# A change to a kernel

A Trainium2 kernel in raw Bass. Each change is traced through the code before it is run; then its result is given, and at the end why.

## The inputs

From the reference program:

~~~python
kernel_name = 'mk_gps_d2_gnn_r16_dc8b11'
~~~

The reference program's inputs, by name, type and shape:

~~~text
x: float32 [6250, 256]
src: int32 [106250]
dst: int32 [106250]
edge_attr_4: float32 [106250, 4]
edge_attr_8: float32 [106250, 8]
node_vec1: float32 [6250, 1]
L0_gnn_W: float32 [256, 256]
L0_gnn_att_src: float32 [4, 64]
L0_gnn_att_dst: float32 [4, 64]
L0_gnn_bias: float32 [256]
L0_mix_w_qkv: float32 [256, 768]
L0_mix_b_qkv: float32 [768]
L0_mix_kln_g: float32 [32]
L0_mix_kln_b: float32 [32]
L0_mix_vln_g: float32 [32]
L0_mix_vln_b: float32 [32]
L0_mix_w1: float32 [256, 256]
L0_mix_b1: float32 [256]
L0_mix_w2: float32 [256, 256]
L0_mix_b2: float32 [256]
L0_ffn_Wr: float32 [256, 8]
L0_ffn_br: float32 [8]
L0_ffn_W1: float32 [8, 256, 512]
L0_ffn_b1: float32 [8, 512]
L0_ffn_W2: float32 [8, 512, 256]
L0_ffn_b2: float32 [8, 256]
L0_ffn_gamma: float32 [256]
L0_ffn_beta: float32 [256]
L1_gnn_sc_w0: float32 [64, 64]
L1_gnn_sc_w1: float32 [64, 64]
L1_gnn_lin1_w0: float32 [64, 64]
L1_gnn_lin1_w1: float32 [64, 64]
L1_gnn_fc_w1: float32 [8, 64]
L1_gnn_fc_w2: float32 [64, 256]
L1_gnn_lin2_w00: float32 [64, 64]
L1_gnn_lin2_w01: float32 [64, 64]
L1_gnn_lin2_w10: float32 [64, 64]
L1_gnn_lin2_w11: float32 [64, 64]
L1_mix_Wqkv: float32 [1536, 256]
L1_mix_Wout: float32 [256, 512]
L1_mix_bout: float32 [256]
L1_ffn_attention_mask: float32 [8, 1, 1, 256]
L1_ffn_wr: float32 [256, 1]
L1_ffn_br: float32 [1]
L1_ffn_w1: float32 [256, 1024]
L1_ffn_b1: float32 [1024]
L1_ffn_w2: float32 [1024, 256]
L1_ffn_b2: float32 [256]
~~~

## The kernel

This version passes the check below. Parts that the changes do not touch are left out, as marked.

~~~python
from contextlib import ExitStack, contextmanager
import concourse.bass as bass
from concourse import mybir
F32 = mybir.dt.float32
I32 = mybir.dt.int32
BF16 = mybir.dt.bfloat16
U32 = mybir.dt.uint32
U16 = mybir.dt.uint16
ALU = mybir.AluOpType
ACT = mybir.ActivationFunctionType
AX = mybir.AxisListType
N = 6250
C = 256
R = 125
# ... lines 15 to 18 left out
P = 128
GT = 5
GE = P * GT
FULL = E // GE
GROUPS = FULL + 1
TAIL = (E - FULL * GE) // GT
ETILES = GROUPS * GT
SLOTS = 6
AHEAD = 3
W = 64
# ... lines 29 to 32 left out
H0, D0 = 4, 64
# ... lines 34 to 72 left out
def blocks(eng, body):
    for u in range(SLOTS):
        body(u, u, u, u, None)
    with eng.Fori(1, CHUNKS + 1) as k:
        for r in range(SLOTS):
            body(k * SLOTS + r, r, SLOTS, SLOTS * CHUNKS + SLOTS - 1, k)
    for u in range(SLOTS * (CHUNKS + 1), GROUPS):
        body(u, u % SLOTS, u, u, None)
# ... lines 81 to 115 left out
        last = nc.vector.tensor_scalar(xn[:, t, :], x[:, t, :], rn[:, t, 0:1], rn[:, t, 1:2], ALU.mult, ALU.add)
    return last
def front0(env, acc, den, iota, adst_all):
    nc, a, sem, ident, ones, stats = (env[k] for k in ("nc", "a", "sem", "ident", "ones", "stats"))
# ... lines 120 to 123 left out
    with ExitStack() as ctx:
        sb = lambda n, s, d=F32: ctx.enter_context(nc.sbuf_tensor("f0_" + n, s, d))
        pb = lambda n, s: ctx.enter_context(nc.psum_tensor("f0_" + n, s, F32))
# ... lines 127 to 142 left out
        grow, sp_ = sb("grow", [1, GROUPS]), sb("sp", [1, GROUPS])
# ... lines 144 to 146 left out
        pT, pH, pR = pb("pT", [128, 2, 512]), pb("pH", [128, 2, 512]), pb("pR", [P, 512])
# ... lines 148 to 155 left out
        with nc.Block() as block:
# ... lines 157 to 234 left out
            def _(v):
                def fold():
                    v.wait_ge(s_w, 48)
                    for i in range(2):
# ... lines 239 to 241 left out
                        for k in range(2):
                            nc.vector.tensor_reduce(wga[:, k, C + 4 * i:C + 4 * i + 4],
                                                    tmp[:, k, :].rearrange("p (h c) -> p h c", h=H0), AX.X, ALU.add)
# ... lines 245 to 247 left out
                def floats():
# ... lines 249 to 255 left out
                    for i, op in enumerate((ALU.min, ALU.max)):
                        nc.vector.tensor_reduce(gm[:, :, i], stf[:, :, :], AX.X, op)
                        nc.vector.tensor_reduce(gmt[:, i:i + 1], tailF[:, :], AX.X, op)
                    v.drain()
                    for i in range(2):
                        for b in range(NB):
                            last = nc.vector.tensor_scalar(gdiag[:, i, b, :], ident[0:QB, 0:QB], gm[:, b, i:i + 1], None, ALU.mult)
                    last.then_inc(s_mm, 1)
                def relative():
# ... lines 265 to 267 left out
                    nc.vector.tensor_copy(grow[:, :], pR[0:1, 0:GROUPS])
                    nc.vector.tensor_copy(baseI[:, 0:GROUPS], pR[0:1, 0:GROUPS])
                    v.drain()
                    nc.vector.tensor_tensor(out=sp_[:, :], in0=pR[0:1, GROUPS:2 * GROUPS], in1=grow[:, :], op=ALU.subtract)
                    v.drain()
                    nc.vector.tensor_reduce(spanI[:, :], sp_[:, :], AX.X, ALU.max)
                    nc.vector.tensor_tensor(out=dstRel[:, 0:ETILES].rearrange("p (g j) -> p g j", j=GT),
                                            in0=dstT[:, :].rearrange("p (g j) -> p g j", j=GT),
                                            in1=pR[:, 0:GROUPS].unsqueeze(2).broadcast_to([P, GROUPS, GT]), op=ALU.subtract)
# ... lines 277 to 356 left out
            def _(pe):
                def transposes(u, s, lo):
# ... lines 359 to 361 left out
                    for k in range(2):
                        for t in range(2):
                            last = nc.tensor.transpose(pT[:, s, k * CH + t * R:k * CH + t * R + R],
                                                       xn[:, s, t, 128 * k:128 * k + 128], ident[0:R, 0:R])
# ... lines 366 to 375 left out
                def ranges():
                    pe.wait_ge(s_mm, 1)
                    for i in range(2):
                        to = pR[:, GROUPS * i:GROUPS * i + GROUPS]
                        nc.tensor.matmul(to[:, 0:FULL], ones[0:QB, :], gdiag[:, i, :, :].rearrange("q b n -> q (b n)"),
                                         start=True, stop=True)
                        last = nc.tensor.matmul(to[:, FULL:GROUPS], ones[0:1, :], gmt[:, i:i + 1], start=True, stop=True)
# ... lines 383 to 411 left out
        out=out, in0=iota.unsqueeze(1).broadcast_to([P, GT, W]),
        in1=env["dstRel"][:, bass.ds(g * GT, GT)].unsqueeze(2).broadcast_to([P, GT, W]), op=ALU.is_equal)
def component_columns(t, k, h):
    n = 2 * k + h
    return t[:, 0:64] if n == 0 else t[:, 63 + n:252 + n + 1:3]
def edges0(env, acc, den, pI, adst_all):
    nc, a, sem, ident, ones = (env[k] for k in ("nc", "a", "sem", "ident", "ones"))
    srcI, baseI, g0, g0b = env["srcI"], env["baseI"], env["g0"], env["g0b"]
    pself = env["pself"]
    HD = 32
    LATE = SLOTS * (CHUNKS + 1)
    KEYS = [LATE + i for i in (2, 3, 6, 7, 8, 9)]
    with ExitStack() as ctx:
        sb = lambda n, s, d=F32: ctx.enter_context(nc.sbuf_tensor("e0_" + n, s, d))
        pb = lambda n, s: ctx.enter_context(nc.psum_tensor("e0_" + n, s, F32))
        ix = sb("ix", [P, SLOTS, GT], I32)
        rows = sb("rows", [P, SLOTS, GT, TAB0])
        dw = sb("dw", [W, SLOTS, 3 * H0], BF16)
        identB = sb("identB", [128, 128], BF16)
        oh = sb("oh", [P, SLOTS, GT, W], BF16)
        ohT = sb("ohT", [W, 2, GT, P], BF16)
        ee = sb("ee", [P, 6, GT, H0])
        lg = sb("lg", [P, GT, H0])
        p = sb("p", [P, 3, GT, H0])
        pp = sb("pp", [P, 3, GT, D0], BF16)
        left = sb("left", [P, GT, H0])
        ohp = sb("ohp", [P, 3, GT, H0, W])
        wkv = env["wkv0"][:, :].rearrange("p (k n) -> p k n", k=3)
        xk = sb("xk", [128, 2, CH])
        sq = sb("sq", [R, 2 * C])
        kvb = sb("kvb", [R, 2 * C])
        ss, sd, ri = (sb(n, [R, 2, 16]) for n in ("ss", "sd", "ri"))
        kvn = sb("kvn", [R, 2, 4, 129])
        epst = sb("epst", [128, 1])
        pT = ctx.enter_context(nc.psum_tensor("e0_pT", [128, 1024], BF16))
        pE = pb("pE", [P, 512])
        pU = pb("pU", [128, 2, 512])
        pKV, pS = pb("pKV", [128, 512]), pb("pS", [128, 512])
        iota = pI[:, 0:W]
        eq = pI[:, W:W + GT * W].rearrange("p (j n) -> p j n", n=W)
        s_row = env["s_rows"][0:GT]
        s_dw = [sem(f"e0_dw{i}") for i in range(SLOTS)]
        s_ix, s_oh, s_T, s_ohT, s_E, s_lg, s_ed, s_p, s_ohp, s_acc, s_add = (
            sem("e0_" + n) for n in ("ix", "oh", "T", "ohT", "E", "logits", "exponents", "p", "weighted", "acc", "added"))
        s_xk, s_kv, s_sq, s_ss, s_sd, s_kvn, s_ks = (
            sem("kv_" + n) for n in ("x", "products", "squares", "sums", "deviations", "normalized", "added"))
        s_eq = sem("e0_equal")
        s_qw, s_wq, s_ld = sem("kv_weights"), sem("kv_prepared"), sem("ahead_inputs")
        s_bp, s_kvb, s_pb = sem("kv_bias_product"), sem("kv_bias_copied"), sem("kv_bias_placed")
        wqkv = sb("wqkv", [128, 3, 3 * C])
        cm = sb("cm", [128, 3, 8])
        amax, am1, amr, amb = sb("amax", [R, H0]), sb("am1", [H0, 1]), sb("amr", [1, H0]), sb("amb", [128, H0])
        dtab, g_ = sb("dtab", [R, TILES, H0]), sb("g_", [R, TILES, H0])
        w1 = sb("w1", [128, 2, C])
        b1c, bqc, gv = (sb(n, [128, 2]) for n in ("b1c", "bqc", "gv"))
        gk = sb("gk", [128, 2, HD])
        wk1 = env["wk1"][:, :].rearrange("p (b n) -> p b n", b=2)
        turned1 = sb("turned1", [128, 2, 512])
        centre = sb("centre", [128, 128])
        ksum, sv = sb("ksum", [128, 2]), sb("sv", [128, 2])
        wqT = env["wkv0"][:, 0:2 * C].rearrange("p (g n) -> p g n", g=2)
        wq = env["wkv0"][:, 2 * C:4 * C].rearrange("p (k n) -> p k n", k=2)
        m1 = wqkv[:, 0, 0:2 * C].rearrange("p (g n) -> p g n", g=2)
        kdiag, dcol = (wqkv[:, 1, C * i:C * i + C].rearrange("p (g n) -> p g n", g=2) for i in range(2))
        sA, kvT = (wqkv[:, 2, C * i:C * i + C].rearrange("p (g n) -> p g n", g=2) for i in range(2))
        s_fw = sem("fold_weights")
        s_f = {k: sem("fold_" + k) for k in ("wq", "qt", "qtc", "kd", "d", "dc", "kvT", "m", "mc", "g", "gc")}
        blank = sb("blank", [8 * T1, T1 // 2 * P])
        s_blank, s_zd, s_ew, s_kw, s_wo, s_t1, s_tc1 = (
            sem("ahead_" + n) for n in ("blank", "zeros", "weights", "key_weights", "out_weights", "turned", "copied"))
        s_td1 = [sem(f"ahead_stored{i}") for i in range(2)]
        s_am, s_amT, s_am1, s_amr, s_amrc, s_amb, s_gb = (
            sem("tab_" + n) for n in ("max", "T", "max1", "row", "row_copied", "broadcast", "self"))
        def one_pass():
            with nc.Block() as block:
                @block.gpsimd
                def _(pool):
                    def step(g, s, lo, hi, k):
                        at = ix[:, s, :] if k is not None else srcI[:, g * GT:g * GT + GT]
                        if k is not None:
                            pool.wait_ge(s_ix, g - SLOTS + 1)
                        if lo >= SLOTS:
                            hold(pool, s_acc, g - SLOTS + 1)
                        for j in range(GT):
# ... lines 496 to 498 left out
                            nc.gpsimd.indirect_dma_start(
                                out=rows[:, s, j, :], out_offset=None, in_=env["tab0"],
                                in_offset=bass.IndirectOffsetOnAxis(ap=at[:, j:j + 1], axis=0))\
# ... lines 502 to 504 left out
                def _(sp):
# ... lines 506 to 561 left out
                    def ahead(lo, hi):
                        if lo == SLOTS - 1:
# ... lines 564 to 573 left out
                        if lo == GROUPS - 1:
# ... lines 575 to 578 left out
                    def step(g, s, lo, hi, k):
# ... lines 580 to 582 left out
                        if lo >= SLOTS:
                            sp.wait_ge(s_E, g - SLOTS + 1)
                        sp.dma_start(dw[:, s, :], env["dst_tab"][bass.ds(base, W), :]).then_inc(s_dw[s], 16)
# ... lines 586 to 591 left out
                def _(act):
                    def turn(g, s, lo):
# ... lines 594 to 596 left out
                        nc.scalar.copy(ohT[:, s % 2, :, :],
# ... lines 598 to 608 left out
                    def step(g, s, lo, hi, k):
# ... lines 610 to 616 left out
                        if hi <= GROUPS - 3:
                            turn(g + 2, (s + 2) % SLOTS, lo + 2)
                        if k is not None and s in (0, 3):
                            act.wait_ge(s_kvb, 1)
                            hold(act, s_kvn, 2 * k + s // 3)
                            nc.scalar.copy(pKV[0:R, :], kvb[:, :]).then_inc(s_pb, 1)
                        if lo >= 3:
                            hold(act, s_acc, g - 2)
                        hold(act, s_ed, g + 1)
                        nc.scalar.activation(p[:, s % 3, :, :], ee[:, 4 + s % 2, :, :], ACT.Exp)
                        if hi < LATE:
                            nc.scalar.copy(ix[:, s, :], srcI[:, bass.ds((g + SLOTS) * GT, GT)]).then_inc(s_ix, 1)
                        nc.scalar.activation(pp[:, s % 3, :, 0:H0], ee[:, 4 + s % 2, :, :], ACT.Exp).then_inc(s_p, 1)
                        if k is not None and s in (1, 4):
                            hold(act, s_kv, 2 * k + 1 + s // 4)
                            nc.scalar.activation(sq[:, :], pKV[0:R, :], ACT.Square).then_inc(s_sq, 1)
                        if k is not None and s in (2, 5):
                            t = s // 5
                            hold(act, s_ss, 2 * k - 1 + t)
                            nc.scalar.activation(sd[:, t, :], ss[:, t, :], ACT.Sqrt, bias=epst[0:R, :], scale=1.0 / HD)\
                              .then_inc(s_sd, 1)
                        if lo == SLOTS - 1:
                            act.wait_ge(s_bp, 1)
                            nc.scalar.copy(kvb[:, :], pKV[0:R, :]).then_inc(s_kvb, 1)
                    blocks(act, step)
                @block.vector
                def _(v):
                    def bounds():
                        nc.vector.tensor_copy(identB[:, :], ident[:, :])
                        nc.vector.tensor_copy(env["den_parts"][:, :], ident[0:3 * H0, 0:H0])
                        v.drain()
                        for i in (1, 2):
                            nc.vector.tensor_tensor(out=env["den_parts"][:, :], in0=env["den_parts"][:, :],
                                                    in1=ident[0:3 * H0, H0 * i:H0 * i + H0], op=ALU.add)
                            v.drain()
                        nc.vector.tensor_reduce(amax[:, :], adst_all[:, :, 0:H0].rearrange("p t c -> p c t"), AX.X, ALU.max)\
                          .then_inc(s_am, 1)
                        hots(0, 0, 0)
                        v.wait_ge(s_amT, 1)
                        nc.vector.tensor_reduce(am1[:, :], pE[0:H0, 0:R], AX.X, ALU.max).then_inc(s_am1, 1)
                        hots(1, 1, 1)
                        v.wait_ge(s_amr, 1)
                        nc.vector.tensor_copy(amr[:, :], pE[0:1, 128:128 + H0]).then_inc(s_amrc, 1)
                        v.wait_ge(s_amb, 1)
                        nc.vector.tensor_copy(amb[:, :], pE[:, 256:256 + H0]).then_inc(s_amrc, 1)
                        v.drain()
                    def selves():
                        nc.vector.tensor_tensor(out=g_[:, :, :], in0=adst_all[:, :, 0:4], in1=adst_all[:, :, 4:8],
                                                op=ALU.add)
                        nc.vector.tensor_tensor(out=dtab[:, :, :], in0=adst_all[:, :, 4:8],
                                                in1=amb[0:R, :].unsqueeze(1).broadcast_to([R, TILES, H0]), op=ALU.add)
                        v.drain()
                        nc.vector.scalar_tensor_tensor(out=pself[:, :, :], in0=g_[:, :, :], scalar=0.2, in1=g_[:, :, :],
                                                       op0=ALU.mult, op1=ALU.max)
                        nc.vector.scalar_tensor_tensor(out=dtab[:, :, :], in0=dtab[:, :, :], scalar=0.2, in1=dtab[:, :, :],
                                                       op0=ALU.mult, op1=ALU.max)
                        v.drain()
                        nc.vector.tensor_tensor(out=g_[:, :, :], in0=pself[:, :, :], in1=dtab[:, :, :], op=ALU.subtract)
                        v.drain().then_inc(s_gb, 1)
                    def centered():
                        nc.vector.memset(pp[:, :, :, :], 0.0)
                        nc.vector.memset(epst[:, :], EPS)
                        nc.vector.memset(blank[:, :], 0.0).then_inc(s_blank, 1)
                        nc.vector.scalar_tensor_tensor(out=centre[:, :], in0=env["mask1"][:, :], scalar=-1.0 / 64,
                                                       in1=ident[:, :], op0=ALU.mult, op1=ALU.add)
                        v.wait_ge(s_qw, 32)
                        for s in (1, 2):
                            src = wqkv[:, :, :].rearrange("p k (h s d) -> p k h s d", s=3, d=HD)[:, :, :, s, :]
                            dst = wkv[:, :, (s - 1) * C:s * C].rearrange("p k (h d) -> p k h d", d=HD)
                            nc.vector.tensor_reduce(cm[:, :, :], src, AX.X, ALU.add)
                            v.drain()
                            nc.vector.tensor_scalar(cm[:, :, :], cm[:, :, :], -1.0 / HD, None, ALU.mult)
                            v.drain()
                            for k in range(3):
                                nc.vector.tensor_tensor(out=dst[:, k, :, :], in0=src[:, k, :, :],
                                                        in1=cm[:, k, :].unsqueeze(2).broadcast_to([128, 8, HD]), op=ALU.add)
                            v.drain()
                        v.drain().then_inc(s_wq, 1)
                    def hots(g, s, lo):
                        if lo >= SLOTS:
                            v.wait_ge(s_acc, g - SLOTS + 1)
                        one_hots(nc, env, iota, oh[:, s, :, :], g).then_inc(s_oh, 1)
                    def add(g, s):
                        base = v.value_load(baseI[0:1, bass.ds(g, 1)], min_val=0, max_val=N)
                        v.wait_ge(s_acc, g + 1)
                        for q in range(2):
                            w = acc[D0 * q:D0 * (q + 1), :, bass.ds(base, W)]
                            part = pU[D0 * q:D0 * (q + 1), s % 2, 0:4 * W].rearrange("p (k h n) -> p k h n", k=2, h=2)
                            nc.vector.tensor_tensor(out=w, in0=w, in1=part[:, :, q, :], op=ALU.add)
                        w = den[:, bass.ds(base, W)]
                        nc.vector.tensor_tensor(out=w, in0=w, in1=pU[0:3 * H0, s % 2, 4 * W:5 * W], op=ALU.add)\
                          .then_inc(s_add, 1)
                    def part(g, s, i):
                        if i == 0:
                            v.wait_ge(s_p, g + 1)
                            nc.vector.tensor_tensor(out=left[:, :, :], in0=p[:, s % 3, :, :], in1=pp[:, s % 3, :, 0:H0],
                                                    op=ALU.subtract)
                        elif i == 1:
                            nc.vector.tensor_copy(pp[:, s % 3, :, H0:2 * H0], left[:, :, :])
                        else:
                            nc.vector.tensor_tensor(out=pp[:, s % 3, :, 2 * H0:3 * H0], in0=left[:, :, :],
                                                    in1=pp[:, s % 3, :, H0:2 * H0], op=ALU.subtract)
                    def exponents(g, s, lo):
                        for j in range(GT):
                            v.wait_ge(s_row[j], 16 * (g + 1))
                        if lo >= 1:
# ... lines 723 to 729 stand in the diff
                        v.drain()
                        nc.vector.tensor_tensor(out=ee[:, 0, :, :], in0=rows[:, s, :, C:C + H0], in1=lg[:, :, :], op=ALU.add)
                        nc.vector.tensor_tensor(out=ee[:, 1, :, :], in0=lg[:, :, :],
                                                in1=amb[:, :].unsqueeze(1).broadcast_to([P, GT, H0]), op=ALU.add)
                        if lo >= 1:
                            part(g - 1, s - 1, 1)
                        v.drain()
                        nc.vector.scalar_tensor_tensor(out=ee[:, 2:4, :, :], in0=ee[:, 0:2, :, :], scalar=0.2,
                                                       in1=ee[:, 0:2, :, :], op0=ALU.mult, op1=ALU.max)
                        if lo >= 1:
                            part(g - 1, s - 1, 2)
                        v.drain()
                        nc.vector.tensor_tensor(out=ee[:, 0, :, :], in0=ee[:, 2, :, :], in1=ee[:, 3, :, :], op=ALU.subtract)
                        v.drain()
                        if lo >= 2:
                            v.wait_ge(s_p, g - 1)
                        nc.vector.tensor_scalar(ee[:, 4 + s % 2, :, :], ee[:, 0, :, :], 0.0, None, ALU.min)\
                          .then_inc(s_ed, 1)
                    def weighted(g, s, lo):
                        v.wait_ge(s_p, g + 1)
                        v.wait_ge(s_eq, g + 1)
                        nc.vector.tensor_tensor(
                            out=ohp[:, s % 3, :, :, :], in0=eq.unsqueeze(2).broadcast_to([P, GT, H0, W]),
                            in1=p[:, s % 3, :, :].unsqueeze(3).broadcast_to([P, GT, H0, W]), op=ALU.mult)\
                          .then_inc(s_ohp, 1)
                    def fold_queries():
                        v.wait_ge(s_kv, 2 + 2 * CHUNKS)
                        for k in range(2):
                            last = nc.vector.tensor_copy(
                                wq[:, k, :].rearrange("p (h d) -> p h d", d=HD),
                                wqkv[:, k, :].rearrange("p (h s d) -> p h s d", s=3, d=HD)[:, :, 0, :])
                        last.then_inc(s_f["wq"], 1)
                    def fold_rows():
# ... lines 763 to 767 left out
                        for g in range(2):
                            last = nc.vector.tensor_scalar(kdiag[:, g, :], ident[:, :], ksum[:, g:g + 1], None, ALU.mult)
# ... lines 770 to 803 left out
                    def step(g, s, lo, hi, k):
# ... lines 805 to 814 left out
                        if hi <= GROUPS - 3:
                            hots(g + 2, (s + 2) % SLOTS, lo + 2)
# ... lines 817 to 823 left out
                        if lo >= 1:
                            weighted(g - 1, (s - 1) % SLOTS, lo - 1)
                        if k is not None and s in (1, 4):
                            v.wait_ge(s_sq, 2 * k - 1 + s // 4)
                            nc.vector.tensor_reduce(ss[:, s // 4, :], sq[:, :].rearrange("p (g d) -> p g d", d=HD), AX.X,
# ... lines 829 to 846 left out
                        if lo == LATE + 5:
                            fold_out()
                        if lo == hi and lo in KEYS:
                            n = KEYS.index(lo)
                            v.wait_ge(s_t1, n + 1)
                            if n >= 2:
                                v.wait_ge(s_td1[n % 2], 16 * (n // 2))
                            nc.vector.tensor_copy(turned1[:, n % 2, :], pKV[:, :]).then_inc(s_tc1, 1)
                            if n < 2:
                                fold_affine(n)
                        if lo == GROUPS - 1:
                            v.wait_ge(s_ohp, g)
                            one_hots(nc, env, iota, eq, g).then_inc(s_eq, 1)
                            for i in range(3):
                                part(g, s, i)
                                v.drain()
                            weighted(g, s, lo)
                            for i in (2, 1, 0):
                                v.drain()
                                add(g - i, s + i)
                            v.drain()
                    blocks(v, step)
                @block.tensor
                def _(pe):
                    def turn(g, s, lo):
                        if lo >= 1:
                            pe.wait_ge(s_ohT, g)
                        hold(pe, s_oh, g + 1)
                        for j in range(GT):
                            last = nc.tensor.transpose(pT[0:W, P * j:P * (j + 1)], oh[:, s, j, :], identB[:, :])
                        last.then_inc(s_T, 1)
# ... lines 878 to 887 stand in the diff
                        pe.wait_ge(s_ohp, g + 1)
                        if lo >= 2:
                            pe.wait_ge(s_add, g - 1)
                        for j in range(GT):
                            for k in range(2):
                                nc.tensor.matmul(pU[:, s % 2, 2 * W * k:2 * W * (k + 1)], rows[:, s, j, 128 * k:128 * k + 128],
                                                 ohp[:, s % 3, j, 2 * k:2 * k + 2, :], start=j + k == 0, stop=j == GT - 1,
                                                 skip_group_check=True)
                        for j in range(GT):
                            last = nc.tensor.matmul(pU[0:D0, s % 2, 4 * W:5 * W], pp[:, s % 3, j, :], oh[:, s, j, :],
                                                    start=False, stop=j == GT - 1, skip_group_check=True)
                        last.then_inc(s_acc, 1)
                    def products(t):
                        for i in range(2):
                            last = nc.tensor.matmul(pKV[0:R, :], xk[:, i, t * R:t * R + R], wkv[:, i, :], start=False,
                                                    stop=i == 1, skip_group_check=True)
                        last.then_inc(s_kv, 1)
                    def key_weights(n):
                        if n == 0:
                            pe.wait_ge(s_kw, 32)
                            pe.wait_ge(s_f["dc"], 1)
                        elif n == 2:
                            pe.wait_ge(s_f["gc"], 1)
                        else:
                            pe.wait_ge(s_tc1, n)
                        if n == 4:
                            pe.wait_ge(s_wo, 16)
                        for i in range(4):
                            to = pKV[:, 128 * i:128 * i + 128]
                            if n < 4:
                                for h in range(2):
# ... lines 919 to 921 left out
                            else:
                                f = 512 * (i % 2) + 128 * (2 * (n - 4) + i // 2)
                                last = nc.tensor.transpose(to, wk1[:, 0, f:f + 128], ident[:, :])
                        last.then_inc(s_t1, 1)
                    def gram(k, t, n):
# ... lines 927 to 930 left out
                        for q in range(2):
                            last = nc.tensor.matmul(pS[:, 258 + q:259 + q], kvn[:, t, q, 0:128], ones[0:R, 0:1],
                                                    start=False, stop=False, skip_group_check=True)
                        last.then_inc(s_ks, 1)
                    def fold(n):
                        pg = pKV[:, :].rearrange("p (g n) -> p g n", g=2)
                        if n == 0:
                            pe.wait_ge(s_f["wq"], 1)
                            for g in range(2):
                                for k in range(2):
                                    last = nc.tensor.transpose(pg[:, g, 128 * k:128 * k + 128],
                                                               wq[:, k, 128 * g:128 * g + 128], ident[:, :])
                            last.then_inc(s_f["qt"], 1)
                        if n == 1:
                            pe.wait_ge(s_f["qtc"], 1)
                            pe.wait_ge(s_f["kd"], 1)
                            for g in range(2):
                                last = nc.tensor.matmul(pKV[:, 128 * g:128 * g + 128], ones[:, :], kdiag[:, g, :], start=True,
                                                        stop=True)
                            last.then_inc(s_f["d"], 1)
                        if n == 4:
                            pe.wait_ge(s_f["kvT"], 2)
                            pe.wait_ge(s_tc1, 2)
                            pe.wait_ge(s_fw, 16 * 20)
                            for g in range(2):
                                last = nc.tensor.matmul(pg[:, g, :], kvT[:, g, :], w1[:, g, :], start=True, stop=True)
                            last.then_inc(s_f["m"], 1)
                        if n == 5:
                            pe.wait_ge(s_f["mc"], 1)
                            for k in range(2):
                                for g in range(2):
                                    nc.tensor.matmul(pg[:, k, :], wqT[:, g, 128 * k:128 * k + 128], m1[:, g, :],
                                                     start=g == 0, stop=g == 1)
                            for f in range(2):
                                for g in range(2):
                                    last = nc.tensor.matmul(pS[:, 300 + f:301 + f], m1[:, g, 128 * f:128 * f + 128], bqc[:, g:g + 1],
                                                            start=g == 0, stop=g == 1)
                            last.then_inc(s_f["g"], 1)
                    def step(g, s, lo, hi, k):
                        if lo == 0:
                            nc.tensor.matmul(pS[:, 0:260], env["zeros"][0:1, :],
                                             env["zeros"][0:1, 0:65].unsqueeze(1).broadcast_to([1, 4, 65]), start=True,
                                             stop=False, skip_group_check=True).then_inc(s_kv, 1)
                            nc.tensor.matmul(pKV[:, :], env["zeros"][0:1, :],
                                             env["zeros"][0:1, :].unsqueeze(1).broadcast_to([1, 4, 128]), start=True,
                                             stop=True).then_inc(s_kv, 1)
                            pe.wait_ge(s_am, 1)
                            nc.tensor.transpose(pE[0:H0, 0:R], amax[:, :], ident[0:R, 0:R]).then_inc(s_amT, 1)
                            turn(0, 0, 0)
                            pe.wait_ge(s_am1, 1)
                            nc.tensor.transpose(pE[0:1, 128:128 + H0], am1[:, :], ident[0:H0, 0:H0]).then_inc(s_amr, 1)
                            pe.wait_ge(s_amrc, 1)
                            nc.tensor.matmul(pE[:, 256:256 + H0], ones[0:1, :], amr[:, :], start=True, stop=True)\
                              .then_inc(s_amb, 1)
# ... lines 985 to 996 stand in the diff
                              .then_inc(s_bp, 1)
                        if k is not None and s == 0:
                            gram(k, 1, 0)
                            pe.wait_ge(s_xk, 16 * k)
                            pe.wait_ge(s_pb, 2 * k - 1)
                            products(0)
                        if k is not None and s == 3:
                            gram(k, 0, 1)
                            pe.wait_ge(s_pb, 2 * k)
                            products(1)
                        if lo == LATE:
                            gram(CHUNKS + 1, 1, 0)
                        if LATE <= lo <= LATE + 5:
                            fold(lo - LATE)
                        if lo == hi and lo in KEYS:
                            key_weights(KEYS.index(lo))
                        if lo == GROUPS - 1:
                            sums(g - 1, (s - 1) % SLOTS, lo - 1)
                            sums(g, s, lo)
                    blocks(pe, step)
        window_loop(env, iota, one_pass, s_row, GROUPS,
                    s_dw + [s_ix, s_oh, s_eq, s_T, s_ohT, s_E, s_lg, s_ed, s_p, s_ohp, s_acc, s_add,
                            s_xk, s_kv, s_sq, s_ss, s_sd, s_kvn, s_ks, s_qw, s_wq, s_bp, s_kvb, s_pb,
                            s_am, s_amT, s_am1, s_amr, s_amrc, s_amb, s_gb,
                            s_blank, s_zd, s_ew, s_kw, s_wo, s_t1, s_tc1, s_ld, s_fw] + s_td1 + list(s_f.values()),
                    W, GROUPS)
def row_bc(ap, parts):
    return ap.rearrange("(o n) -> o n", o=1).broadcast_to([parts, ap.shape[0]])
def first_inputs(env):
    a, b = env["wk1"], env["wkv0"]
    return [tuple(t[0:n, i:i + 2 * w].rearrange("p (t c) -> p t c", t=2) for t, n, i, w in (
        (a, R, C * 2 * s, C), ((a, b)[s], R, 4 * C * (1 - s), TAB0), ((a, b)[s], 128, (4 * C) * (1 - s) + 2 * TAB0, CH)))
        for s in range(2)]
def back0(env, acc, den):
    nc, a, sem, ident, ones, stats = (env[k] for k in ("nc", "a", "sem", "ident", "ones", "stats"))
# ... lines 1032 to 1034 left out
    with ExitStack() as ctx:
        sb = lambda n, s, d=F32: ctx.enter_context(nc.sbuf_tensor("b0_" + n, s, d))
        pb = lambda n, s: ctx.enter_context(nc.psum_tensor("b0_" + n, s, F32))
# ... lines 1038 to 1056 left out
        pU, pH, pO, pT = (pb("pU", [R, 2, 512]), pb("pH", [128, 2, 512]), pb("pO", [R, 2, 512]), pb("pT", [128, 512]))
# ... lines 1058 to 1070 left out
        with nc.Block() as block:
# ... lines 1072 to 1098 left out
            def _(act):
# ... lines 1100 to 1141 left out
                def step(u, r, lo, hi):
                    s, n = r % 2, (r + 1) % 4
                    if lo == 0:
                        for i in range(2):
                            pick(i, i, i)
                        nc.scalar.activation(warm[:, :], ones[0:1, 0:1], ACT.Gelu)
# ... lines 1148 to 1173 left out
            def _(v):
# ... lines 1175 to 1188 left out
                def step(u, q, lo, hi):
                    s = q % 2
                    if lo == 0:
# ... lines 1192 to 1195 left out
                        nc.vector.tensor_copy(ones3[:, :], ones[0:3, 0:R])
# ... lines 1197 to 1206 left out
                        nc.vector.tensor_scalar(crow[:, 3, :], cpart[:, 0, :], ident[0:3, 0:1], None, ALU.mult)
                        v.drain()
                        nc.vector.scalar_tensor_tensor(out=crow[:, 0, :], in0=cpart[:, 1, :], scalar=ident[0:3, 1:2],
                                                       in1=crow[:, 3, :], op0=ALU.mult, op1=ALU.add)
                        v.drain()
                        for t in range(2):
                            nc.vector.scalar_tensor_tensor(out=crow3[:, t, :], in0=cpart[:, 2, :], scalar=ident[0:3, 2:3],
# ... lines 1214 to 1260 left out
            def _(pe):
                def front(u, q, s, lo):
# ... lines 1263 to 1265 left out
                    for t in range(2):
                        for k in range(2):
                            nc.tensor.transpose(pU[:, s, t * C + 128 * k:t * C + 128 * k + 128],
                                                us[:, s, k, t * R:t * R + R], ident[:, :])
# ... lines 1270 to 1283 left out
                def turn(u, s, lo):
# ... lines 1285 to 1287 left out
                    for k in range(2):
                        for t in range(2):
                            last = nc.tensor.transpose(pT[:, k * CH + t * R:k * CH + t * R + R],
                                                       xn1[:, s, t, 128 * k:128 * k + 128], ident[0:R, 0:R])
# ... lines 1292 to 1315 left out
def ffn0(env, z):
    nc, a, sem, ident, ones, stats = (env[k] for k in ("nc", "a", "sem", "ident", "ones", "stats"))
# ... lines 1318 to 1320 left out
    with ExitStack() as ctx:
        sb = lambda n, s, d=F32: ctx.enter_context(nc.sbuf_tensor("m_" + n, s, d))
        pb = lambda n, s: ctx.enter_context(nc.psum_tensor("m_" + n, s, F32))
# ... lines 1324 to 1328 left out
        lg = sb("lg", [1, 8, E8])
# ... lines 1330 to 1344 left out
        pH, pO, pT = pb("pH", [128, NF // 2, 512]), pb("pO", [R, 512]), pb("pT", [128, 512])
        st = z[0:QB1, 2, 0:NB * GE1].bitcast(I32).rearrange("q (b e) -> q b e", b=NB)
        gm = sb("gm", [QB1, 2, NB, SUB])
        at = [0]
        def part(parts, n):
            at[0] += n
            return z[0:parts, 3, at[0] - n:at[0]]
# ... lines 1352 to 1361 left out
        pY = pb("pY", [R, 512])
# ... lines 1363 to 1368 left out
        s_b1, s_w2, s_ws, s_l, s_act, s_l2, s_e, s_wb = (
            sem("m_" + n) for n in ("biases1", "weights2", "scaled", "logits", "exp", "l2", "experts", "wB"))
# ... lines 1371 to 1375 left out
        with nc.Block() as block:
# ... lines 1377 to 1473 left out
            def _(act):
                for n, (i, w) in enumerate(((1, E8), (3, E8), (6, 2))):
                    act.wait_ge(s_l2, n + 1)
                    nc.scalar.activation(lg[:, i, 0:w], lg[:, i, 0:w], ACT.Exp).then_inc(s_act, 1)
                nc.scalar.activation(lg[:, 7, 0:1], ones[0:1, 0:1], ACT.Gelu)
# ... lines 1479 to 1536 left out
            def _(v):
                ts, tt = nc.vector.tensor_scalar, nc.vector.tensor_tensor
                v.wait_ge(s_l, 1)
                nc.vector.scalar_tensor_tensor(out=lg[:, 0, :], in0=pO[0:1, 0:E8], scalar=1.0 / N, in1=br[:, :],
                                               op0=ALU.mult, op1=ALU.add)
                v.drain()
                def softmax(src, dst, n, w, m):
                    nc.vector.tensor_reduce(sm[:, m:m + 1], lg[:, src, 0:w], AX.X, ALU.max)
                    v.drain()
                    ts(lg[:, dst, 0:w], lg[:, src, 0:w], sm[:, m:m + 1], None, ALU.subtract).then_inc(s_l2, 1)
                    v.wait_ge(s_act, n + 1)
                    nc.vector.tensor_reduce(sm[:, m + 1:m + 2], lg[:, dst, 0:w], AX.X, ALU.add)
# ... lines 1549 to 1552 left out
                ts(lg[:, 1, :], lg[:, 1, :], sm[:, 1:2], None, ALU.mult)
                v.drain()
                ts(lg[:, 2, :], lg[:, 1, :], float(N) / CAPACITY, None, ALU.mult)
                v.drain()
                nc.vector.reciprocal(lg[:, 2, :], lg[:, 2, :])
                v.drain()
                ts(lg[:, 2, :], lg[:, 2, :], 1.0, None, ALU.min)
                v.drain()
                tt(out=lg[:, 4, :], in0=lg[:, 1, :], in1=lg[:, 2, :], op=ALU.mult)
                v.drain()
                softmax(4, 3, 1, E8, 2)
                ts(lg[:, 3, :], lg[:, 3, :], sm[:, 3:4], None, ALU.mult)
                v.drain()
                nc.vector.max(lg[:, 5, :], lg[:, 3, :])
                v.drain()
                nc.vector.max_index(ei[:, :], lg[:, 5, :], lg[:, 3, :])
                v.drain().then_inc(s_e, 1)
                softmax(5, 6, 2, 2, 4)
                ts(sm[:, 6:8], lg[:, 6, 0:2], sm[:, 5:6], None, ALU.mult)
                v.drain().then_inc(s_wb, 1)
                def extremes():
# ... lines 1574 to 1577 left out
                    for i, op in enumerate((ALU.min, ALU.max)):
                        for b in range(NB):
                            nc.vector.tensor_reduce(gm[:, i, b, :], stf[:, b, :].rearrange("q (s e) -> q s e", s=SUB), AX.X, op)
                    v.drain().then_inc(s_mm, 1)
                def relative():
# ... lines 1583 to 1589 left out
                    nc.vector.tensor_reduce(env["spanI"][:, :], sp_[:, :], AX.X, ALU.max)
# ... lines 1591 to 1674 left out
            def _(pe):
# ... lines 1676 to 1679 left out
                nc.tensor.matmul(pT[:, 0:2], ones[0:1, :], sm[0:1, 6:8], start=True, stop=True).then_inc(s_l, 1)
# ... lines 1681 to 1704 left out
                def turn(u, s, lo):
# ... lines 1706 to 1708 left out
                    for k in range(2):
                        for t in range(2):
                            last = nc.tensor.transpose(pT[:, k * CH + t * R:k * CH + t * R + R],
                                                       xn2[:, s, t, 128 * k:128 * k + 128], ident[0:R, 0:R])
# ... lines 1713 to 1741 left out
def edges1(env, z):
    nc, a, sem, ident = (env[k] for k in ("nc", "a", "sem", "ident"))
# ... lines 1744 to 1747 left out
    with ExitStack() as ctx:
        sb = lambda n, s, d=F32: ctx.enter_context(nc.sbuf_tensor("e1_" + n, s, d))
        pb = lambda n, s: ctx.enter_context(nc.psum_tensor("e1_" + n, s, F32))
# ... lines 1751 to 1766 left out
        pH = pb("pH", [128, 512])
        pT = pH[0:8 * T1, P * PAIRS:P * (PAIRS + 1)]
        pW, pU, pKV, pS = pb("pW", [P, 4, 512]), pb("pU", [128, 512]), pb("pKV", [128, 512]), pb("pS", [128, 512])
# ... lines 1770 to 1791 left out
        def one_pass():
            with nc.Block() as block:
                @block.gpsimd
                def _(pool):
                    def step(g, r, lo, hi, c):
                        at = ix[:, r, :] if lo < hi else srcI[:, g * T1:g * T1 + T1]
# ... lines 1798 to 1801 left out
                        for j in range(T1):
# ... lines 1803 to 1807 left out
                            nc.gpsimd.indirect_dma_start(
                                out=rows[:, r % PER, j, :], out_offset=None, in_=env["tab1"],
                                in_offset=bass.IndirectOffsetOnAxis(ap=at[:, j:j + 1], axis=0))\
# ... lines 1811 to 1843 left out
                def _(act):
# ... lines 1845 to 1882 left out
                    def step(g, r, lo, hi, c):
                        q = r % PER
                        if lo == 0:
                            nc.scalar.activation(ta[0:1, 0:1], env["ones"][0:1, 0:1], ACT.Silu)
# ... lines 1887 to 1998 left out
                def _(pe):
                    def front(g, s, lo, c):
# ... lines 2001 to 2003 left out
                        nc.tensor.transpose(pT, edges[:, s, 0:8 * T1], ident[:, :])\
# ... lines 2005 to 2040 left out
                    def flip(g):
                        pe.wait_ge(s_us, g + 1)
                        for k in range(4):
                            last = nc.tensor.transpose(pU[:, QW * k:QW * k + QW], us[:, 128 * k:128 * k + 128],
                                                       ident[0:QW, 0:QW])
# ... lines 2046 to 2127 left out
def back1(env, z):
    nc, a, sem, ident, stats, attr = (env[k] for k in ("nc", "a", "sem", "ident", "stats", "attr"))
# ... lines 2130 to 2132 left out
    with ExitStack() as ctx:
        sb = lambda n, s, d=F32: ctx.enter_context(nc.sbuf_tensor("b1_" + n, s, d))
        pb = lambda n, s: ctx.enter_context(nc.psum_tensor("b1_" + n, s, F32))
# ... lines 2136 to 2146 left out
        pA, pB = pb("pA", [R, 2, 512]), pb("pB", [R, 2, 512])
# ... lines 2148 to 2156 left out
        with nc.Block() as block:
# ... lines 2158 to 2230 left out
            def _(v):
                def weigh(u, s):
# ... lines 2233 to 2236 left out
                    nc.vector.tensor_reduce(wsel[:, bass.ds(u * 2, 2)], pr[:, :, :], AX.X, ALU.add)
# ... lines 2238 to 2292 left out
def ffn1(env):
    nc, a, sem, ident, ones, wsel = (env[k] for k in ("nc", "a", "sem", "ident", "ones", "wsel"))
# ... lines 2295 to 2303 left out
    with ExitStack() as ctx:
        sb = lambda n, s, d=F32: ctx.enter_context(nc.sbuf_tensor("o_" + n, s, d))
        pb = lambda n, s: ctx.enter_context(nc.psum_tensor("o_" + n, s, F32))
# ... lines 2307 to 2310 left out
        onesB, before, beforeB = sb("onesB", [R, R], BF16), sb("before", [R, 2, R]), sb("beforeB", [R, 2, R], BF16)
# ... lines 2312 to 2324 left out
        both = sb("both", [R, 2, TILES], BF16)
# ... lines 2326 to 2347 left out
        pH, pO, pS = pb("pH", [128, NF // 2, 512]), pb("pO", [R, 2, 512]), pb("pS", [128, 512])
        pT = pb("pT", [128, 512])
# ... lines 2350 to 2355 left out
        def select(v):
# ... lines 2357 to 2378 left out
            for n in range(ROUNDS):
# ... lines 2380 to 2384 left out
                with nc.allow_low_precision(reason="counts up to 50"):
                    nc.vector.tensor_reduce(cnt[:, :], cmp_[:, :, :], AX.X, ALU.add)
# ... lines 2387 to 2463 left out
        with nc.Block() as block:
# ... lines 2465 to 2530 left out
            def _(act):
                nc.scalar.copy(onesB[:, :], ones[0:R, 0:R]).then_inc(s_cast, 1)
# ... lines 2533 to 2535 left out
                nc.scalar.activation(warm[:, :], ones[0:1, 0:1], ACT.Gelu_apprx_tanh)
# ... lines 2537 to 2563 left out
            def _(pe):
# ... lines 2565 to 2592 left out
                def turn(u):
# ... lines 2594 to 2596 left out
                    for k in range(2):
                        for t in range(tiles(u)):
                            last = nc.tensor.transpose(pT[:, k * CH + t * R:k * CH + t * R + R],
                                                       xg[:, u % 4, t, 128 * k:128 * k + 128], ident[0:R, 0:R])
# ... lines 2601 to 2631 left out
            def _(v):
                select(v)
                v.wait_ge(s_w, 64)
                for u in range(UNITS):
# ... lines 2636 to 2640 left out
                    nc.vector.tensor_reduce(dot[:, 0:n], pr[:, 0:n, :], AX.X, ALU.add)
# ... lines 2642 to 2673 left out
def gps_kernel(nc, a, out):
# ... lines 2675 to 2678 left out
    with nc.allow_non_contiguous_dma(reason="bias columns and rows of a strided weight"), ExitStack() as ctx:
        sb = lambda n, s, d=F32: ctx.enter_context(nc.sbuf_tensor(n, s, d))
        env = dict(
# ... lines 2682 to 2691 left out
            ident=sb("ident", [128, 128]), ones=sb("ones", [128, 128]), zeros=sb("zeros", [1, 128]),
# ... lines 2693 to 2705 left out
        ident, ones, zeros = env["ident"], env["ones"], env["zeros"]
        with phase(env):
            s_zero = env["sem"]("const_zeroed")
            with nc.Block() as block:
                @block.gpsimd
                def _(pool):
                    nc.gpsimd.memset(ident[:, :], 0.0).then_inc(s_zero, 1)
                    nc.gpsimd.memset(ones[:, :], 1.0)
                    nc.gpsimd.memset(zeros[:, :], 0.0)
                    pool.wait_ge(s_zero, 1)
                    nc.gpsimd.affine_select(out=ident[:, :], in_=ident[:, :], compare_op=ALU.not_equal, fill=1.0,
# ... lines 2717 to 2753 left out
    last = index[E - GE1:E]
# ... lines 2755 to 2783 left out
~~~

## The check

Each version is built for the chip and then run in the instruction-level simulator with its race detector on. The run must end, and the outputs must be finite and agree with the reference within bounds. A version can fail by a data race, a semaphore race, a deadlock, NaN or inf, wrong values, a read of memory that it has not written, or a refusal by the build. The simulator fills memory that was never written with NaN and refuses most reads of bytes that still belong to an earlier tile. The race detector takes semaphore waits and drains, with what follows from them, as order. Queue order serves between TensorE's matmuls and transposes, except in the row-tile case below; on another engine it does not order a compute instruction's write after an earlier compute instruction's read, whatever the distance. It also counts as data races, when nothing orders them, two engines on one PSUM bank and 32-partition quadrant, reads included; two matmuls from different row tiles of one tiling mode into one bank and quadrant; and two Pool instructions in which different Q7 cores both read or both write the same 16 partitions, the cores being counted from each operand's start partition. A wait on an engine's compute instruction covers its earlier compute instructions. Most reads of SBUF or PSUM bytes last written under another tensor's name are refused, padding included.

## Change 1, to the kernel above

~~~diff
--- before.py
+++ after.py
@@ -723,7 +723,7 @@
                             v.wait_ge(s_ed, g)
                         v.wait_ge(s_E, g + 1)
                         nc.vector.tensor_reduce(
-                            lg[:, :, :], pE[:, 0:3 * H0 * GT].rearrange("p (j i c) -> p j c i", i=3, c=H0), AX.X,
+                            lg[:, :, :], pE[:, 64 * (s % 2):64 * (s % 2) + 3 * H0 * GT].rearrange("p (j i c) -> p j c i", i=3, c=H0), AX.X,
                             ALU.add).then_inc(s_lg, 1)
                         if lo >= 1:
                             part(g - 1, s - 1, 0)
@@ -878,10 +878,11 @@
                     def logits(g, s, lo):
                         pe.wait_ge(s_ohT, g + 1)
                         pe.wait_ge(s_dw[s], (g // SLOTS + 1) * 16)
-                        if lo >= 1:
-                            pe.wait_ge(s_lg, g)
+                        if lo >= 2:
+                            pe.wait_ge(s_lg, g - 1)
+                        at = 64 * (s % 2)
                         for j in range(GT):
-                            last = nc.tensor.matmul(pE[:, 3 * H0 * j:3 * H0 * j + 3 * H0], ohT[:, s % 2, j, :], dw[:, s, :],
+                            last = nc.tensor.matmul(pE[:, at + 3 * H0 * j:at + 3 * H0 * j + 3 * H0], ohT[:, s % 2, j, :], dw[:, s, :],
                                                     start=True, stop=True)
                         last.then_inc(s_E, 1)
                     def sums(g, s, lo):
@@ -985,12 +986,12 @@
                             turn(1, 1, 1)
                             pe.wait_ge(s_amrc, 2)
                             logits(0, 0, 0)
+                        if hi <= GROUPS - 2:
+                            logits(g + 1, (s + 1) % SLOTS, lo + 1)
                         if hi <= GROUPS - 3:
                             turn(g + 2, (s + 2) % SLOTS, lo + 2)
                         if lo >= 2:
                             sums(g - 2, (s - 2) % SLOTS, lo - 2)
-                        if hi <= GROUPS - 2:
-                            logits(g + 1, (s + 1) % SLOTS, lo + 1)
                         if lo == SLOTS - 1:
                             pe.wait_ge(s_wq, 1)
                             nc.tensor.matmul(pKV[0:R, :], ones[0:1, 0:R], wkv[0:1, 2, :], start=True, stop=True)\
~~~

### Trace

1. Hunks in order.
- Vector `exponents`: the `tensor_reduce` now reads `pE[:, 64*(s%2) : 64*(s%2)+60]` instead of `pE[:, 0:60]`, and still increments `s_lg`.
- PE `logits`: the `s_lg` wait goes from `lo >= 1`, value g, to `lo >= 2`, value g-1. The matmuls write `pE` from `at = 64*(s%2)`, then increment `s_E`.
- PE `step`: `logits(g + 1, ...)` moves ahead of `turn(g + 2)` and `sums(g - 2)`.

2. Columns. 3*H0*GT = 3*4*5 = 60. Even slots use 0..59, odd slots 64..123. The set-up items sit at 0..124 (transposed `amax`), 128..131 and 256..259. The `amax` item is read by the reduce to `am1`, and PE waits `s_am1` before its next transpose, so it is dead before `logits(0)`. SLOTS is 6, which is even, so s%2 equals g%2 in all three parts of `blocks`; writer and reader agree on the half. Slice `at+12j : at+12j+12` with j=4 and at=64 ends at 124. Values and bounds hold.

3. Banks. `pE = pb("pE", [P, 512])` is 512 fp32, 2 KiB per partition: exactly one bank, over all four quadrants. Both halves therefore lie in one bank. The matmul's output covers 128 partitions (`ohT[:, s % 2, j, :]` has P columns) and the reduce reads 128 partitions. Is PE's write of one half kept apart in time from Vector's read of the other? The Trainium skill's PSUM page says that two engines collide on a bank and quadrant even at disjoint columns, and that the hardware does not arbitrate. The check counts that as a data race.

4. First trip. PE step with lo=0: `logits(0,0,0)` writes columns 0..59 and takes `s_E` to 1. Right after it comes `logits(1, 1, 1)`. Its waits are `s_ohT >= 2`, `s_dw[1] >= 16`, and no `s_lg` wait, as lo=1 is below 2. Vector's `exponents(0)` waits `s_E >= 1` and reads columns 0..59. Before the change, `logits(1)` waited `s_lg >= 1`, the increment of that very reduce.

5. Does `s_ohT >= 2` imply the reduce anyway? `turn(1,1,1)` on PE precedes `logits(0)`, and its `s_oh` comes from `hots(1,1,1)` inside `bounds`, before any `exponents`. The scalar copy into `ohT` slot 1 raises `s_ohT`. Act's `step` prints `turn(g + 2)` ahead of `hold(act, s_ed, g + 1)`; where turns 0 and 1 are issued is in left-out lines. But no printed line makes `ohT` slot 1 depend on group 0's logits. `s_dw[1]` for the first round carries no wait on `s_E`, as that wait needs lo >= SLOTS. Nothing printed closes the pair.

6. Middle trip, g=20: PE step 20 runs `logits(21)` with `s_lg >= 20`, meaning the reduces of groups 0..19 are done. The reduce of group 20 raises `s_lg` to 21 and needs `s_E >= 21`, met by `logits(20)` in PE step 19. So `logits(21)` writes one half while `exponents(20)` may read the other. Other PE waits passed by then: step 19's `turn(21)` wants `s_oh >= 22`, from Vector step 19's `hots(21)`; `sums(17)` wants `s_ohp >= 18`. Vector's `step` prints `weighted(g - 1)`, so `s_ohp` 18 belongs to step 18. Both lie before Vector's work on group 20 if `exponents(g)` is called in step g. That call is left out, but `part(g - 1, s - 1, ...)` inside it needs `s_p >= g`, consistent with step g. The `ohT` wait reaches back no nearer: Act's `turn(21)` stands in its step 19, before `s_ed >= 20`.

7. Last trip: `logits(GROUPS-1)` runs at g = GROUPS-2 with `s_lg >= GROUPS-2`, again one short of the reduce of group GROUPS-2. The pattern holds throughout.

8. Does the reordering lock up? `logits(g+1)` needs `ohT(g+1)`, whose PE transpose was issued in step g-1 (or at lo=0), so it does not depend on the later `turn(g+2)` of the same step. `s_lg >= g` needs `exponents(g-1)`, fed by `logits(g-1)` and rows. `part(g-2)` inside it needs Act's `s_p`, which needs `s_acc` of older sums, all issued in earlier PE steps. No cycle appears in the printed lines.

9. Weighing: columns, parity and liveness close. The weakened `s_lg` wait leaves a TensorE write and a Vector read on the same bank and all four quadrants unordered from group 1 onwards, and the detector counts that whatever the columns. Forecast: a PSUM bank conflict between `logits(g+1)` and the reduce in `exponents(g)`, first on groups 1 and 0.

Verdict before the run: it fails with a data race (chance of passing: 4 in 100).

### Result

The version failed with a data race.

~~~text
PsumBankConflict: PSUM bank conflict (core 0): DVE READ(e0_pE) and the earlier PE WRITE(e0_pE) both use PSUM bank 2, partitions 0-31, and nothing orders them: the earlier instruction is PE instruction #229 and engine DVE is only synchronized with PE instructions through #224.
Prior Instruction I-4691 :  PE Matmult out=[dt.float32@e0_pE_set+112:[[512, 128], [1, 12]]] in=[dt.bfloat16@e0_dw_set+12:[[72, 64], [1, 12]], dt.bfloat16@e0_ohT_set+1152:[[1280, 64], [1, 128]]] start_tensor_calc=True stop_tensor_calc=True tile_size=(64, 128) tile_position=(0, 0)  update:S[e0_E]++1
Current Instruction I-3226 : DVE TensorReduce wait:S[e0_E]>=1 out=[dt.float32@e0_lg_set:[[20, 128], [1, 20]]] in=[dt.float32@e0_pE_set:[[512, 128], [12, 5], [1, 4], [4, 3]]] op=AluOpType.add axis=AxisListType.X  update:S[e0_logits]++1
~~~

## Trying a fix

Step 4 found this: the DVE reduce of group 0 waits `s_E` 1 (synchronized through PE #224) while PE #229, group 1's matmul at `e0_pE`+112, shares bank 2. The weakened `s_lg` wait needs each half in its own bank; restoring that wait would undo the overlap.

~~~diff
--- before.py
+++ after.py
@@ -445,5 +445,5 @@
         epst = sb("epst", [128, 1])
         pT = ctx.enter_context(nc.psum_tensor("e0_pT", [128, 1024], BF16))
-        pE = pb("pE", [P, 512])
+        pE = pb("pE", [P, 1024])
         pU = pb("pU", [128, 2, 512])
         pKV, pS = pb("pKV", [128, 512]), pb("pS", [128, 512])
@@ -724,5 +724,5 @@
                         v.wait_ge(s_E, g + 1)
                         nc.vector.tensor_reduce(
-                            lg[:, :, :], pE[:, 64 * (s % 2):64 * (s % 2) + 3 * H0 * GT].rearrange("p (j i c) -> p j c i", i=3, c=H0), AX.X,
+                            lg[:, :, :], pE[:, 512 * (s % 2):512 * (s % 2) + 3 * H0 * GT].rearrange("p (j i c) -> p j c i", i=3, c=H0), AX.X,
                             ALU.add).then_inc(s_lg, 1)
                         if lo >= 1:
@@ -881,5 +881,5 @@
                         if lo >= 2:
                             pe.wait_ge(s_lg, g - 1)
-                        at = 64 * (s % 2)
+                        at = 512 * (s % 2)
                         for j in range(GT):
                             last = nc.tensor.matmul(pE[:, at + 3 * H0 * j:at + 3 * H0 * j + 3 * H0], ohT[:, s % 2, j, :], dw[:, s, :],
~~~

Neighbouring groups now use different banks; a bank's next write comes two groups later, after `s_lg >= g - 1` covers its last read. The set-up items stay in the first bank, finished before `logits(0)`. The risk is space: `pT`, `pE`, `pU`, `pKV` and `pS` take seven banks, and `pE` sitting at bank 2 suggests one more below, likely `pI`, so exactly eight. A left-out allocation or wait could still break this. Chance of passing: 86 in 100.

The patched version passed the check.

The pass confirms that one bank per group parity cures the race, and that the larger `pE` still fits in PSUM. It adds no order and keeps the relaxed `s_lg` wait and the new call order. It gives up one more PSUM bank. That `pI` holds the bank below remains the forecast's guess at left-out lines. The patched version was not run on a chip.

## Why change 1 failed

The deciding rule is that two engines may not use one PSUM bank and quadrant at the same time, whatever the columns; it comes from the Trainium skill's PSUM page and the check. Before the change, `if lo >= 1: pe.wait_ge(s_lg, g)` held each `logits` until the previous group's reduce was done. By that page a chip is harmed if the accesses coincide: `PSUM_COLLISION`, with wrong data for colliding reads.

The trace in hindsight. Steps 3 and 4 decided the verdict, and they hold. Step 2 is loose where it says that PE waits `s_am1` before its next transpose: the transposes of `turn(0, 0, 0)` into `pT` come first, and the wait precedes only the next transpose into `pE`; its conclusion stands.

Steps 5 and 6 rested partly on left-out lines, the place of the `exponents` call and of the first Act turns, and said so. The result settles the doubt for groups 0 and 1; the message says nothing of the middle and last trips. Step 8's finding of no cycle is supported by the patched version, which leaves the waits and the order of calls as change 1 has them.

To carry over. When a change double-buffers a PSUM tile and relaxes the wait between a TensorE writer and a Vector reader, check that the two buffers lie in different banks (or quadrants), since disjoint columns of one bank still collide.
